# A change to a kernel

A Trainium2 kernel in Tile. Each change is traced through the code before it is run; then its result is given, and at the end why.

## The inputs

The reference program's inputs, by name, type and shape:

~~~text
x: float32 [2, 512, 1024]
ctx_4096: float32 [2, 1024, 1024]
L0_attn_Wq: float32 [1024, 1024]
L0_attn_Wk: float32 [1024, 256]
L0_attn_Wv: float32 [1024, 256]
L0_attn_Wo: float32 [1024, 1024]
L0_xattn_x1_scale: float32 [1]
L0_xattn_x1_zp: float32 [1]
L0_xattn_x2_scale: float32 [1]
L0_xattn_x2_zp: float32 [1]
L0_ffn_weight: float32 [1024, 1024]
L0_ffn_bias: float32 [1024]
~~~

## The kernel

This version passes the check below.

~~~python
from contextlib import ExitStack
import math
import concourse.bass as bass
import concourse.tile as tile
from concourse import mybir
from concourse.masks import make_identity
from concourse._compat import with_exitstack
F32 = mybir.dt.float32
F16 = mybir.dt.float16
BF16 = mybir.dt.bfloat16
I32 = mybir.dt.int32
I16 = mybir.dt.int16
U8 = mybir.dt.uint8
AF = mybir.ActivationFunctionType
ALU = mybir.AluOpType
AX = mybir.AxisListType
PSUM = bass.MemoryType.PSUM
ET = mybir.EngineType
ORDERED = {ET.PE, ET.Activation, ET.DVE, ET.Pool}
B, T, D = 2, 512, 1024
T_ = T
LEAD = 5
ZERO, LN0, LN1, LNP, LNQ = 51.0, 2.5, 18.0, 3.3, 3.4
V0T = (22, 24, 26, 28)
XT = (-9, -8, -7, -6)
V1T = (39, 43, 47, 50)
WD = 1.05
ZB = 36
MB = -12
LNH = (1, 0)
NS = 12
AW, R0, RA, RH, RL = 8.0, 8.9, 11.6, 12.8, 13.9
TB, TC = 19.0, 35.0
SPL, TRN, ROW = 11.3, 12.2, 12.5
PVT = (9.6, 10.8, 12.2, 13.0)
ADD = ((1, 13.0), (2, 15.9), (3, 18.0))
SUM = 21.3
FIN = (22.0, 22.7, 25.0, 26.0, 28.0, 28.9, 30.0)
NT = T // 128
KT = D // 128
NH, NKV, HD = 32, 8, 32
GS = NH // NKV
EPS = 1e-5
NEG = -3.0e38
@with_exitstack
def layer_kernel(
    ctx: ExitStack,
    tc: tile.TileContext,
    x: bass.AP,
    cx: bass.AP,
    wq: bass.AP,
    wk: bass.AP,
    wv: bass.AP,
    wo: bass.AP,
    s1: bass.AP,
    z1: bass.AP,
    s2: bass.AP,
    z2: bass.AP,
    fwt: bass.AP,
    fb: bass.AP,
    cosd: bass.AP,
    sind: bass.AP,
    out: bass.AP,
):
    nc = tc.nc
    V, A, G, PE = nc.vector, nc.scalar, nc.gpsimd, nc.tensor
    A.preload_act_table_set("natural_log_exp_and_others")
    cnt = [0]
    def mk(pool, shape, dt, tag, **k):
        cnt[0] += 1
        return pool.tile(list(shape), dt, tag=tag, name=f"{tag}_{cnt[0]}", **k)
    const = ctx.enter_context(tc.tile_pool(name="const", bufs=1))
    small = ctx.enter_context(tc.tile_pool(name="small", bufs=4))
    big = ctx.enter_context(tc.tile_pool(name="big", bufs=1))
    ps_s = ctx.enter_context(tc.tile_pool(name="ps_s", bufs=2, space=PSUM))
    ps_t = ctx.enter_context(tc.tile_pool(name="ps_t", bufs=2, space=PSUM))
    ps_v = ctx.enter_context(tc.tile_pool(name="ps_v", bufs=3, space=PSUM))
    ps_a = ctx.enter_context(tc.tile_pool(name="ps_a", bufs=1, space=PSUM))
    rawp = ctx.enter_context(tc.tile_pool(name="rawp", bufs=4))
    wp = ctx.enter_context(tc.tile_pool(name="wp", bufs=6))
    identf = mk(const, [128, 128], F32, "identf")
    make_identity(nc, identf)
    ident16 = mk(const, [128, 128], F16, "ident16")
    V.tensor_copy(ident16, identf)
    identb = mk(const, [128, 128], BF16, "identb")
    V.tensor_copy(identb, identf)
    ones = mk(const, [128, 128], F32, "ones")
    V.memset(ones, 1.0)
    onesb = mk(const, [128, 128], BF16, "onesb")
    V.memset(onesb, 1.0)
    nmask = mk(const, [128, 128], BF16, "nmask")
    V.memset(nmask, 0.0)
    G.affine_select(nmask, nmask, pattern=[[-1, 128]], compare_op=ALU.is_ge, fill=NEG, base=0, channel_multiplier=1)
    cosb = mk(const, [128, T], F32, "cosb")
    sinb = mk(const, [128, T], F32, "sinb")
    ctxT = [mk(big, [128, 2, KT, T], F16, f"ctx{b}") for b in range(B)]
    def rstd_of(mv, n=128):
        v = mk(small, [128, 1], F32, "rs_v")
        V.tensor_scalar(v, mv[:, 1:2], EPS, None, ALU.add)
        ln = mk(small, [128, 1], F32, "rs_ln")
        A.activation(ln, v, AF.Ln)
        y = mk(small, [128, 1], F32, "rs_y")
        A.activation(y, ln, AF.Exp, scale=-0.5)
        t = mk(small, [128, 1], F32, "rs_t")
        V.tensor_tensor(t, y, y, ALU.mult)
        V.scalar_tensor_tensor(t, t, -0.5, v, ALU.mult, ALU.mult)
        r = mk(small, [128, 1], F32, "rs_r")
        V.scalar_tensor_tensor(r, t, 1.5, y, ALU.add, ALU.mult)
        return r
    def stats(xt):
        st = mk(small, [128, 2, 6], F32, "bnst")
        for i in range(2):
            V.bn_stats(st[:, i, :], xt[:, i * 512:(i + 1) * 512])
        mv = mk(small, [128, 2], F32, "bnmv")
        V.bn_aggr(mv, st)
        return mv, rstd_of(mv)
    def wload(src):
        sv = src.rearrange("(k p) n -> p k n", p=128)
        raws = []
        for h in range(2):
            raw = mk(rawp, [128, 4, 256], F32, "raw")
            nc.sync.dma_start(out=raw, in_=sv[:, 4 * h:4 * h + 4, :])
            raws.append(raw)
        return raws
    def wsplit_at(T, src, wf, done, n=128, dt=1.0, eng=None, lo_t=None, lead=5.0):
        st = {}
        kk = 512 // n
        np_ = KT // kk
        def load():
            if n == 256:
                st["raws"] = wload(src())
            else:
                raw = mk(rawp, [128, KT, n], F32, "raw")
                nc.sync.dma_start(out=raw, in_=src().rearrange("(k p) n -> p k n", p=128))
                st["raws"] = [raw]
        def raw_(i):
            m = np_ // len(st["raws"])
            return st["raws"][i // m][:, (i % m) * kk:(i % m + 1) * kk, :]
        def out_(j, i):
            return st["w"][j][:, i * kk:(i + 1) * kk, :]
        def square(i):
            if i == 0:
                st["w"] = wf()
                st["ss"] = mk(small, [128, np_], F32, f"w_ss{np_}", bufs=2)
            A.activation(out_(0, i), raw_(i), AF.Square, accum_out=st["ss"][:, i:i + 1])
        def total():
            st["tot"] = mk(ps_s, [128, 512], F32, "s")
            PE.matmul(st["tot"][:, 0:np_], lhsT=ones, rhs=st["ss"], start=True, stop=True)
        def clamp():
            n2 = st["n2"] = mk(small, [128, 1], F32, "w_n2", bufs=2)
            V.tensor_reduce(n2, st["tot"][:, 0:np_], AX.X, ALU.add)
            V.tensor_scalar(n2, n2, 1e-36, 1e38, ALU.max, ALU.min)
        def root():
            ln = mk(small, [128, 1], F32, "w_ln", bufs=2)
            A.activation(ln, st["n2"], AF.Ln)
            st["p"] = mk(small, [128, 1], F32, "w_p", bufs=2)
            A.activation(st["p"], ln, AF.Exp, scale=-0.5)
        def power():
            cnt[0] += 1
            p2 = st["p2"] = const.tile([128, 1], F32, tag=f"w_p2_{cnt[0]}", name=f"w_p2_{cnt[0]}")
            V.tensor_scalar(p2.bitcast(I32), st["p"].bitcast(I32), 0x7F800000, None, ALU.bitwise_and)
            st["sg"] = mk(small, [128, 1], F32, "w_sg", bufs=2)
            V.tensor_scalar(st["sg"], p2, 16384.0, None, ALU.mult)
            done(p2)
        def high(i):
            if eng is None:
                A.activation(out_(0, i), raw_(i), AF.Copy, scale=st["sg"])
            elif eng is V:
                V.tensor_scalar(out_(0, i), raw_(i), st["sg"], None, ALU.mult)
            else:
                G.tensor_scalar(raw_(i), raw_(i), st["sg"], 1.0, ALU.mult, ALU.mult)
                V.tensor_copy(out_(0, i), raw_(i))
        def low(i):
            if eng is G:
                G.tensor_tensor(out_(1, i), raw_(i), out_(0, i), ALU.subtract)
            else:
                V.scalar_tensor_tensor(out_(1, i), raw_(i), st["sg"], out_(0, i), ALU.mult, ALU.subtract)
        at_(T - lead, load)
        for i in range(np_):
            at_(T + dt * i, lambda i=i: square(i))
        e = T + dt * (np_ - 1)
        at_(e + dt + 0.4, total)
        at_(e + dt + 0.6, clamp)
        at_(e + dt + 0.9, root)
        at_(e + dt + 1.2, power)
        for i in range(np_):
            at_(e + dt + 1.5 + dt * i, lambda i=i: high(i))
            at_(e + dt + 2.1 + dt * i if lo_t is None else lo_t[i], lambda i=i: low(i))
    def mm3(ps, wh, wl, ah, al, kt, nk, wside):
        pairs = ((wh, ah), (wl, ah), (wh, al)) if wside else ((ah, wh), (al, wh), (ah, wl))
        for i, (l, r) in enumerate(pairs):
            PE.matmul(ps, lhsT=l, rhs=r, start=(kt == 0 and i == 0), stop=(kt == nk - 1 and i == 2))
    ev = []
    def at_(t, fn):
        ev.append((t, len(ev), fn))
    def flush(end=None):
        todo = sorted((e for e in ev if end is None or e[0] < end), key=lambda v: v[:2])
        ev[:] = [e for e in ev if end is not None and e[0] >= end]
        for _, _, fn in todo:
            fn()
    woT = []
    so = [None] * 4
    def wo_prep(T, h, c, lo_t=None):
        n = 2 * h + c
        cs = slice(c * 256, (c + 1) * 256)
        def half():
            if len(woT) == h:
                woT.append(mk(xnp, [128, 2, KT, 512], F16, "big16"))
            return woT[h][:, 0, :, cs], woT[h][:, 1, :, cs]
        def done(p):
            s = so[n] = const.tile([128, 1], F32, tag=f"so{n}", name=f"so{n}")
            V.tensor_tensor(s, p, wsc["v"], ALU.mult)
            V.reciprocal(s, s)
            V.tensor_scalar(s, s, 2.0 ** -24, None, ALU.mult)
        wsplit_at(T, lambda: wo[:, n * 256:(n + 1) * 256], half, done, n=256, lo_t=lo_t)
    wsc = {}
    sc = mk(const, [128, 4], F32, "sc")
    inv = mk(const, [128, 2], F32, "inv")
    cc = mk(const, [128, 2], F32, "cc")
    cu = mk(const, [128, 2], U8, "cu")
    rr = mk(const, [128, 2], F32, "rr")
    ncc = mk(const, [128, 2], F32, "ncc")
    s12 = mk(const, [128, 4], F32, "s12")
    def scalars():
        for i, a in enumerate((s1, z1, s2, z2)):
            nc.sync.dma_start(out=sc[:, i:i + 1], in_=a.partition_broadcast(128))
        for i in range(2):
            V.reciprocal(inv[:, i:i + 1], sc[:, 2 * i:2 * i + 1])
            V.tensor_copy(cu[:, i:i + 1], sc[:, 2 * i + 1:2 * i + 2])
            V.tensor_copy(cc[:, i:i + 1], cu[:, i:i + 1])
            V.tensor_tensor(rr[:, i:i + 1], sc[:, 2 * i + 1:2 * i + 2], cc[:, i:i + 1], ALU.subtract)
        V.tensor_scalar(ncc, cc, -1.0, None, ALU.mult)
        V.tensor_tensor(s12[:, 0:1], sc[:, 0:1], sc[:, 2:3], ALU.mult)
        V.scalar_tensor_tensor(s12[:, 1:2], rr[:, 0:1], -1.0, s12[:, 0:1], ALU.mult, ALU.mult)
        V.scalar_tensor_tensor(s12[:, 2:3], rr[:, 1:2], -1.0, s12[:, 0:1], ALU.mult, ALU.mult)
        V.tensor_tensor(s12[:, 3:4], rr[:, 0:1], rr[:, 1:2], ALU.mult)
        V.scalar_tensor_tensor(s12[:, 3:4], s12[:, 3:4], float(D), s12[:, 0:1], ALU.mult, ALU.mult)
    NTI = B * NT
    x2s = {}
    tl_st = [{} for _ in range(NTI)]
    def wo_half(i, h, T=None, pool=None, tag="v", wd=WD):
        b, tt = divmod(i, NT)
        st = tl_st[i]
        cols = slice(tt * 128, (tt + 1) * 128)
        pool = ps_v if pool is None else pool
        def begin():
            if h == 0:
                if b == 0:
                    st["x1"] = mk(wp, [128, D], F32, "w_hl")
                else:
                    if tt == 0:
                        x2s[b] = mk(big, [128, NT, D], F32, "ctx0")
                    st["x1"] = x2s[b][:, tt, :]
                nc.sync.dma_start(out=st["x1"], in_=x[b, cols, :])
        def mm(k):
            if k == 0:
                st["ps", h] = mk(pool, [128, 512], F32, tag)
            mm3(st["ps", h], woT[h][:, 0, k, :], woT[h][:, 1, k, :], ctxT[b][:, 0, k, cols], ctxT[b][:, 1, k, cols], k, KT, False)
        def evac():
            for j in range(2):
                js = slice(h * 512 + j * 256, h * 512 + (j + 1) * 256)
                V.scalar_tensor_tensor(st["x1"][:, js], st["ps", h][:, j * 256:(j + 1) * 256], so[2 * h + j], st["x1"][:, js], ALU.mult, ALU.add)
        if T is None:
            begin()
            for k in range(KT):
                mm(k)
            evac()
            return
        at_(T - 4, begin)
        for k in range(KT):
            at_(T + wd * k, lambda k=k: mm(k))
        at_(T + wd * KT, evac)
    def t_wo(i):
        b, tt = divmod(i, NT)
        st = tl_st[i]
        if "x1" not in st:
            for h in range(2):
                wo_half(i, h)
        st["rt"] = mk(const, [128, 1], F32, f"rt{i}")
        mv, r = stats(st["x1"])
        a1 = mk(small, [128, 2], F32, "a1")
        V.tensor_tensor(a1[:, 0:1], r, inv[:, 0:1], ALU.mult)
        V.tensor_tensor(a1[:, 1:2], mv[:, 0:1], a1[:, 0:1], ALU.mult)
        V.tensor_tensor(a1[:, 1:2], sc[:, 1:2], a1[:, 1:2], ALU.subtract)
        q1u = mk(t1, [128, D], U8, "q8", bufs=2)
        V.tensor_scalar(q1u, st["x1"], a1[:, 0:1], a1[:, 1:2], ALU.mult, ALU.add)
        q1 = mk(t1, [128, D], BF16, "q16", bufs=2)
        rs = mk(small, [128, 1], F32, "rsum")
        A.activation(q1, q1u, AF.Identity, bias=ncc[:, 0:1], accum_out=rs)
        V.tensor_scalar(st["rt"], rs, s12[:, 2:3], s12[:, 3:4], ALU.mult, ALU.add)
        tp = mk(ps_s, [128, KT, 128], BF16, "s")
        for k in range(KT):
            PE.transpose(tp[:, k, :], q1[:, k * 128:(k + 1) * 128], identb)
        if i % 2 == 0:
            st["q1T2"] = mk(wp, [128, 2, KT, 128], BF16, "w_hl")
        st["q1T"] = tl_st[i - i % 2]["q1T2"][:, i % 2]
        A.activation(st["q1T"], tp, AF.Copy)
    xnp = ctx.enter_context(tc.tile_pool(name="xnp", bufs=2))
    with ExitStack() as at:
        kvp = at.enter_context(tc.tile_pool(name="kvp", bufs=1))
        qsp = at.enter_context(tc.tile_pool(name="qsp", bufs=4))
        rp = at.enter_context(tc.tile_pool(name="rp", bufs=2))
        pp = at.enter_context(tc.tile_pool(name="pp", bufs=2))
        kst = mk(kvp, [98, B, NKV, T], F16, "kst")
        vt = mk(kvp, [128, B, NT, NKV * HD], F32, "vt")
        xn = {}
        xts = {}
        def x_load(j):
            xt = xts[j] = mk(pp, [128, D], F32, "p1", bufs=2) if j % 4 < 2 else mk(qsp, [128, D], F32, "qst")
            b, tt = divmod(j, NT)
            nc.sync.dma_start(out=xt, in_=x[b, tt * 128:(tt + 1) * 128, :])
        def ln_at(T, b, tt):
            j = b * NT + tt
            cols = slice(tt * 128, (tt + 1) * 128)
            st = {}
            def a():
                if tt == 0:
                    xn[b] = mk(xnp, [128, 2, KT, T_], F16, "big16")
                s = mk(small, [128, 2, 6], F32, "bnst")
                for i in range(2):
                    V.bn_stats(s[:, i, :], xts[j][:, i * 512:(i + 1) * 512])
                st["mv"] = mk(small, [128, 2], F32, "bnmv")
                V.bn_aggr(st["mv"], s)
                st["v"] = mk(small, [128, 1], F32, "rs_v")
                V.tensor_scalar(st["v"], st["mv"][:, 1:2], EPS, None, ALU.add)
            def b_():
                ln = mk(small, [128, 1], F32, "rs_ln")
                A.activation(ln, st["v"], AF.Ln)
                st["y"] = mk(small, [128, 1], F32, "rs_y")
                A.activation(st["y"], ln, AF.Exp, scale=-0.5)
            def c():
                y, v = st["y"], st["v"]
                t = mk(small, [128, 1], F32, "rs_t")
                V.tensor_tensor(t, y, y, ALU.mult)
                V.scalar_tensor_tensor(t, t, -0.5, v, ALU.mult, ALU.mult)
                r = mk(small, [128, 1], F32, "rs_r")
                V.scalar_tensor_tensor(r, t, 1.5, y, ALU.add, ALU.mult)
                st["r"] = mk(small, [128, 1], F32, "r10")
                V.tensor_scalar(st["r"], r, 1024.0, None, ALU.mult)
            def d():
                V.tensor_scalar(xts[j], xts[j], st["mv"][:, 0:1], st["r"], ALU.subtract, ALU.mult)
            def e():
                st["hi"] = mk(rp, [128, D], F16, ("ro_n", "ro_y")[tt % 2], bufs=1)
                if LNH[b]:
                    A.copy(st["hi"], xts[j])
                else:
                    V.tensor_copy(st["hi"], xts[j])
            def f():
                st["lo"] = mk(pp, [128, D], F16, ("p2", "p3")[tt % 2], bufs=1)
                G.tensor_tensor(st["lo"], xts[j], st["hi"], ALU.subtract)
            def g(n):
                st["tp", n] = mk(ps_t, [128, KT, 128], F16, "t")
                for k in range(KT):
                    PE.transpose(st["tp", n][:, k, :], st[n][:, k * 128:(k + 1) * 128], ident16)
            def h(n):
                if n == "hi":
                    A.activation(xn[b][:, 0, :, cols], st["tp", n], AF.Copy)
                else:
                    V.tensor_copy(xn[b][:, 1, :, cols], st["tp", n])
            for t, fn in ((0, a), (1.4, b_), (1.6, c), (2.1, d), (2.75, e), (3.3, f), (3.4, lambda: g("hi")), (4.8, lambda: h("hi")), (5.2, lambda: g("lo")), (7.4, lambda: h("lo"))):
                at_(T + t, fn)
        def rope_mul(ps, st, i):
            if i == 0:
                st["u"] = mk(rp, [128, T_], F32, "ro_u")
                st["t"] = mk(rp, [128, T_], F32, "ro_s")
            u, t = st["u"], st["t"]
            if i == 0:
                V.tensor_tensor(t[0:64, :], ps[64:128, :], sinb[64:128, :], ALU.mult)
            elif i == 1:
                V.tensor_tensor(t[64:128, :], ps[0:64, :], sinb[0:64, :], ALU.mult)
            else:
                V.tensor_tensor(u, ps, cosb, ALU.mult)
        def rope_add(st):
            G.tensor_tensor(st["u"], st["u"], st["t"], ALU.add)
        def rope_hi(st):
            st["hl"] = mk(rp, [128, 2, T], F16, "ro_hl")
            A.copy(st["hl"][:, 0, :], st["u"])
        def rope_lo(st):
            V.tensor_tensor(st["hl"][:, 1, :], st["u"], st["hl"][:, 0, :], ALU.subtract)
        def proj_at(T, dt, b, wf, pool, tag, fin, sp=1.0, steps=None):
            st = {}
            def piece(k, i):
                if k == 0 and i == 0:
                    st["ps"] = mk(pool, [128, 512], F32, tag)
                w = wf()
                l = w[0 if i != 1 else 1][:, k, :]
                r = xn[b][:, 0 if i < 2 else 1, k, :]
                PE.matmul(st["ps"], lhsT=l, rhs=r, start=(k == 0 and i == 0), stop=(k == KT - 1 and i == 2))
            def tile_(tt):
                if tt == 0:
                    st["ps"] = mk(pool, [128, 512], F32, tag)
                w = wf()
                ts = slice(tt * 128, (tt + 1) * 128)
                for k in range(KT):
                    mm3(st["ps"][:, ts], w[0][:, k, :], w[1][:, k, :], xn[b][:, 0, k, ts], xn[b][:, 1, k, ts], k, KT, True)
            if steps:
                for tt, t in enumerate(steps):
                    at_(t, lambda tt=tt: tile_(tt))
                T = steps[-1] + 1.1 - dt * KT
            else:
                for k in range(KT):
                    for i in range(3):
                        at_(T + dt * (k + i / 3), lambda k=k, i=i: piece(k, i))
            e = T + dt * KT - AW
            for i in range(3):
                at_(e + R0 + sp * i, lambda i=i: rope_mul(st["ps"], st, i))
            d = 2 * (sp - 1)
            at_(e + d + RA, lambda: rope_add(st))
            at_(e + d + RH, lambda: rope_hi(st))
            at_(e + d + RL, lambda: rope_lo(st))
            at_(e + d + RL + 0.1, lambda: fin(st["hl"]))
        def kproj_at(T, dt, b, c, sp=1.0, steps=None):
            def fin(hl):
                gs = slice(4 * c, 4 * c + 4)
                for j in range(3):
                    nc.sync.dma_start(out=kst[32 * j:32 * j + 32, b, gs, :], in_=hl[:, j // 2, :])
            proj_at(T, dt, b, lambda: W["k", c], ps_v, "v", fin, sp, steps)
        def stage_a(T, dt, u, sp=1.0, steps=None):
            g, b = units[u]
            def fin(hl):
                qst = un[u]["qst"] = mk(qsp, [98, GS, T_], F16, "qst")
                for j in range(3):
                    nc.sync.dma_start(out=qst[32 * j:32 * j + 32, :, :], in_=hl[:, j % 2, :])
            proj_at(T, dt, b, lambda: W[g], ps_a, "a", fin, sp, steps)
        def vproj_at(T, b, tt):
            st = {}
            def mm():
                st["ps"] = mk(ps_v, [128, 512], F32, "v")
                for k in range(KT):
                    cols = slice(tt * 128, (tt + 1) * 128)
                    mm3(st["ps"][:, 0:256], W["v"][0][:, k, :], W["v"][1][:, k, :], xn[b][:, 0, k, cols], xn[b][:, 1, k, cols], k, KT, False)
            at_(T, mm)
            at_(T + 2.2, lambda: A.activation(vt[:, b, tt, :], st["ps"][:, 0:256], AF.Copy, scale=2.0 ** -14))
        def stage_b(T, u, sp=1.0):
            g, b = units[u]
            st = un[u]
            st["nm"] = None
            def tile_(j, qt, n, per, h0):
                if j == 0:
                    st["nm"] = mk(small, [128, GS, NT], F32, "nm")
                ps = st["s", j] = mk(ps_s, [128, 512], F32, "s")
                pv = ps[:, 0:per * n].rearrange("p (h n) -> p h n", n=n)
                for h in range(per):
                    PE.matmul(pv[:, h, :], lhsT=st["qst"][0:96, h0 + h, qt * 128:(qt + 1) * 128], rhs=kst[0:96, b, g, 0:n], start=True, stop=False)
                    PE.matmul(pv[:, h, n - 128:n], lhsT=identb, rhs=nmask, start=False, stop=True)
            def reduce_(j, qt, n, per, h0):
                pv = st["s", j][:, 0:per * n].rearrange("p (h n) -> p h n", n=n)
                V.tensor_reduce(st["nm"][:, h0:h0 + per, qt], pv, AX.X, ALU.max, negate=True)
            def split():
                nm = st["nm"].rearrange("p a b -> p (a b)")
                r = st["r"] = mk(small, [128, 2, GS * NT], F16, "rhl")
                V.tensor_scalar(r[:, 0, :], nm, 2.0 ** -15, None, ALU.mult)
                V.scalar_tensor_tensor(r[:, 1, :], nm, 2.0 ** -15, r[:, 0, :], ALU.mult, ALU.subtract)
            def turn():
                st["tp"] = mk(ps_s, [128, 128], F16, "s")
                PE.transpose(st["tp"][0:32, :], st["r"].rearrange("p a b -> p (a b)"), ident16)
            def rows():
                rt = mk(small, [32, 128], F16, "rt")
                A.copy(rt, st["tp"][0:32, :])
                nc.sync.dma_start(out=st["qst"][96:98, :, :], in_=rt)
            j = 0
            for qt in (3, 2, 1, 0):
                n = 128 * (qt + 1)
                per = 512 // n if qt < 2 else 1
                for h0 in range(0, GS, per):
                    a = (j, qt, n, per, h0)
                    at_(T + sp * j, lambda a=a: tile_(*a))
                    at_(T + sp * j + 0.5, lambda a=a: reduce_(*a))
                    j += 1
            e = T + (sp - 1) * j
            at_(e + SPL, split)
            at_(e + TRN, turn)
            at_(e + ROW, rows)
        def stage_c(T, u):
            g, b = units[u]
            st = un[u]
            def tile_(j, kc, q0, n, per, h0):
                ps = st["t", j] = mk(ps_t, [128, 512], F32, "t")
                sv = ps[:, 0:per * n].rearrange("p (h n) -> p h n", n=n)
                for h in range(per):
                    PE.matmul(sv[:, h, :], lhsT=kst[0:98, b, g, q0:q0 + 128], rhs=st["qst"][0:98, h0 + h, q0:T_], start=True, stop=True)
            def exp_(j, kc, q0, n, per, h0):
                if h0 == 0:
                    st["p", kc] = mk(pp, [128, GS, n], F32, f"p{kc}", bufs=2 if kc < 2 else 1)
                sv = st["t", j][:, 0:per * n].rearrange("p (h n) -> p h n", n=n)
                A.activation(st["p", kc][:, h0:h0 + per, :], sv, AF.Exp, scale=W[g, "c"])
            def select(kc):
                d = st["p", kc][:, :, 0:128]
                G.affine_select(d, d, pattern=[[0, GS], [1, 128]], compare_op=ALU.is_ge, fill=0.0, base=0, channel_multiplier=-1)
            def pv(kc):
                q0 = 128 * kc
                if kc == 0:
                    st["pv"] = mk(ps_v, [128, 512], F32, "v")
                for h in range(GS):
                    PE.matmul(st["pv"][32 * h:32 * h + 32, q0:T_], lhsT=vt[:, b, kc, 32 * g:32 * g + 32], rhs=st["p", kc][:, h, :],
                              start=(kc == 0), stop=(kc == NT - 1), tile_position=(0, 32 * h))
            def add(kc):
                q0 = 128 * kc
                G.tensor_tensor(st["p", 0][:, :, q0:T_], st["p", 0][:, :, q0:T_], st["p", kc], ALU.add)
            def sums():
                st["sp"] = mk(ps_v, [128, 512], F32, "v")
                for h in range(GS):
                    PE.matmul(st["sp"][32 * h:32 * h + 32, :], lhsT=ones[:, 0:32], rhs=st["p", 0][:, h, :], start=True, stop=True, tile_position=(0, 32 * h))
            def inv_a():
                st["cn"] = mk(rp, [128, 512], F32, "ro_n", bufs=1)
                A.activation(st["cn"], st["sp"], AF.Ln)
            def inv_b():
                st["y"] = mk(rp, [128, 512], F32, "ro_y", bufs=1)
                A.activation(st["y"], st["cn"], AF.Exp, scale=-1.0)
            def n1():
                V.tensor_tensor(st["cn"], st["sp"], st["y"], ALU.mult)
            def n2():
                V.scalar_tensor_tensor(st["y"], st["cn"], -2.0, st["y"], ALU.add, ALU.mult)
            def n3():
                V.scalar_tensor_tensor(st["cn"], st["pv"], -1.0, st["y"], ALU.mult, ALU.mult)
            def hi_():
                A.copy(ctxT[b][:, 0, g, :], st["cn"])
            def lo_():
                V.tensor_tensor(ctxT[b][:, 1, g, :], st["cn"], ctxT[b][:, 0, g, :], ALU.subtract)
            j = 0
            for kc in range(NT):
                q0 = 128 * kc
                n = T_ - q0
                per = 512 // n if kc > 1 else 1
                for h0 in range(0, GS, per):
                    a = (j, kc, q0, n, per, h0)
                    at_(T + j + 0.6, lambda a=a: tile_(*a))
                    at_(T + j + 0.9, lambda a=a: exp_(*a))
                    j += 1
            for kc, t in enumerate((4.3, 8.3, 10.3, 11.3)):
                at_(T + t, lambda kc=kc: select(kc))
            for kc, t in enumerate(PVT):
                at_(T + t, lambda kc=kc: pv(kc))
            for kc, t in ADD:
                at_(T + t, lambda kc=kc: add(kc))
            at_(T + SUM, sums)
            for d, fn in zip(FIN, (inv_a, inv_b, n1, n2, n3, hi_, lo_)):
                at_(T + d, fn)
        units = [(g, 0) for g in range(LEAD)]
        for g in range(NKV):
            units.append((g, 1))
            if g + LEAD < NKV:
                units.append((g + LEAD, 0))
        un = [{} for _ in units]
        NU = len(units)
        W = {}
        VE = None
        def v_split(T, **k):
            def tile_():
                w = mk(pp, [128, 2, KT, 256], F16, "p0")
                W["v"] = (w[:, 0], w[:, 1])
                return W["v"]
            def done(p):
                wsc["v"] = p
            wsplit_at(T, lambda: wv, tile_, done, n=256, **k)
        def k_split(T, c, **k):
            def tile_():
                if c == 0:
                    W["k"] = mk(pp, [128, 2, 2, KT, 128], F16, "p0")
                W["k", c] = (W["k"][:, c, 0], W["k"][:, c, 1])
                return W["k", c]
            def done(p):
                wsc["k", c] = p
            wsplit_at(T, lambda: wk[:, c * 128:(c + 1) * 128], tile_, done, **k)
        def q_split(T, g, **k):
            def tile_():
                w = mk(wp, [128, 2, KT, 128], F16, "w_hl")
                W[g] = (w[:, 0], w[:, 1])
                return W[g]
            def done(pq):
                cs = const.tile([128, 1], F32, tag=f"cs{g}", name=f"cs{g}")
                t = mk(small, [128, 1], F32, "cst")
                V.tensor_tensor(t, pq, wsc["k", g // 4], ALU.mult)
                V.reciprocal(cs, t)
                V.tensor_scalar(cs, cs, 2.0 ** -20 / math.sqrt(HD), None, ALU.mult)
                W[g, "c"] = cs
            wsplit_at(T, lambda: wq[:, g * 128:(g + 1) * 128], tile_, done, **k)
        Z = -ZERO
        for j in range(NT):
            at_(Z + XT[j], lambda j=j: x_load(j))
            at_(Z + 9 + 2 * j, lambda j=j: x_load(j + NT))
        def tables():
            nc.sync.dma_start(out=cosb, in_=cosd)
            nc.sync.dma_start(out=sinb, in_=sind)
        at_(Z - 5, tables)
        for b in range(B):
            for i in range(2):
                at_(Z + 25 + 2.5 * (2 * b + i), lambda b=b, i=i: G.memset(kst[96:98, b, 4 * i:4 * i + 4], 32768.0))
        for tt in range(NT):
            ln_at(Z + LN0 + LNP * tt, 0, tt)
            ln_at(Z + LN1 + LNQ * tt, 1, tt)
        k_split(Z + 3, 0, dt=0.5, lead=11.5)
        q_split(Z + 5, 0, dt=0.5, lead=12.5)
        v_split(Z + 10, dt=0.5, lead=14.5, eng=VE)
        q_split(Z + 20, 1, dt=0.5, eng=G, lead=8)
        k_split(Z + 26, 1, dt=0.5, eng=G, lead=8)
        q_split(Z + 30, 2, dt=0.5, eng=G, lead=8)
        for tt, t in enumerate(V0T):
            vproj_at(Z + t, 0, tt)
        for tt, t in enumerate(V1T):
            vproj_at(Z + t, 1, tt)
        kproj_at(0, 0.55, 0, 0, 0.5, [Z + LN0 + LNP * tt + 8.3 for tt in range(NT)])
        stage_a(0, 0.55, 0, 0.5, [Z + LN0 + LNP * tt + 8.4 for tt in range(NT)])
        stage_a(Z + 32.6, 0.55, 1, 0.5)
        stage_b(Z + ZB, 0, 0.62)
        kproj_at(Z + 37.4, 0.55, 0, 1, 0.5)
        stage_a(Z + 42, 0.55, 2, 0.5)
        kproj_at(Z + 47, 0.55, 1, 0, 0.5)
        kproj_at(-3, 0.6, 1, 1, 0.5)
        q_split(Z + 34, 3, dt=0.5, eng=G, lead=8)
        q_split(Z + 38, 4, dt=0.5, eng=G, lead=8)
        for g in range(5, NKV):
            u = units.index((g, 0))
            q_split(NS * u - TC - 10 + 0.2, g, lo_t=(NS * u - TC - 5, NS * u - TC - 4))
        for u in range(NU):
            stage_c(NS * u, u)
            if u:
                stage_b(NS * u - TC + TB + (2 if u == 1 else 0), u)
            if u > 2:
                stage_a(NS * u - TC, AW / 8, u)
        e0 = NS * units.index((NKV - 1, 0)) - TC + AW
        wo_prep(e0 + 4.2, 0, 0, lo_t=(e0 + 12, e0 + 13, e0 + 15, e0 + 17))
        wo_prep(e0 + 16.2, 0, 1, lo_t=(e0 + 24, e0 + 25, e0 + 27, e0 + 29))
        e1 = NS * (NU - 1) - TC + AW
        wo_prep(e1 + 4.2, 1, 0, lo_t=(e1 + 15, e1 + 18, e1 + 20, e1 + 22))
        wo_prep(e1 + 14.2, 1, 1, lo_t=(e1 + 27, e1 + 30, e1 + 32, e1 + 34))
        for tt in range(NT):
            wo_half(tt, 0, e1 + 3.5 + 8.9 * tt, ps_a, "a")
        for tt in range(NT):
            wo_half(tt, 1, NS * NU + 1.5 + 4.6 * tt, ps_a, "a", 0.55)
        flush(MB)
        ms = tc.manual_schedule(engines=ORDERED)
        ms.__enter__()
        flush()
        ms.__exit__(None, None, None)
    scalars()
    t1 = ctx.enter_context(tc.tile_pool(name="t1", bufs=1, reuse_waits="tile"))
    tl = ctx.enter_context(tc.tile_pool(name="tl", bufs=1, reuse_waits="tile"))
    t2 = ctx.enter_context(tc.tile_pool(name="t2", bufs=1, reuse_waits="tile"))
    q2 = []
    colt = []
    def q2_prep(b, part):
        if part == 0:
            q2.append(mk(tl, [128, KT, D], BF16, f"q2_{b}"))
        q = q2[b]
        for c in (2 * part, 2 * part + 1):
            cs = slice(c * 256, (c + 1) * 256)
            for h, raw in enumerate(wload(cx[b][:, cs])):
                u = mk(t2, [128, 4, 256], U8, "cv", bufs=2)
                V.tensor_scalar(u, raw, inv[:, 1:2], sc[:, 3:4], ALU.mult, ALU.add)
                if h:
                    A.activation(q[:, 4 * h:4 * h + 4, cs], u, AF.Identity, bias=ncc[:, 1:2])
                else:
                    G.tensor_scalar(q[:, 4 * h:4 * h + 4, cs], u, ncc[:, 1:2], 1.0, ALU.add, ALU.mult)
    def q2_cols(b):
        ct = mk(tl, [128, D], F32, "colt")
        colt.append(ct)
        for h in range(2):
            hs = slice(h * 512, (h + 1) * 512)
            ps = mk(ps_a, [128, 512], F32, "a")
            for k in range(KT):
                PE.matmul(ps, lhsT=onesb, rhs=q2[b][:, k, hs], start=(k == 0), stop=(k == KT - 1))
            A.activation(ct[:, hs], ps, AF.Copy, scale=s12[:, 1:2])
    fw = mk(tl, [128, KT, D], F16, "fw")
    bq = mk(tl, [128, D], I16, "bq")
    wmx = mk(const, [128, 2, KT], F32, "wmx")
    xmx = mk(const, [128, 2, NTI], F32, "xmx")
    lim = mk(const, [128, 2], F32, "lim")
    def over(v, scale, bias, dst, i):
        for j in range(2):
            d = mk(t2, list(v.shape), BF16, "junk")
            A.activation(d, v, AF.Relu, bias=bias, scale=scale if j == 0 else -scale, accum_out=dst[:, j, i:i + 1])
    def fw_prep(part):
        if part == 0:
            V.memset(lim[:, 0:1], -63.0)
            V.memset(lim[:, 1:2], -2048.0)
            fbt = mk(rawp, [128, D], F32, "raw")
            nc.sync.dma_start(out=fbt, in_=fb.partition_broadcast(128))
            V.tensor_scalar(bq, fbt, 256.0, None, ALU.mult)
        for c in (2 * part, 2 * part + 1):
            cs = slice(c * 256, (c + 1) * 256)
            for h, raw in enumerate(wload(fwt[:, cs])):
                w16 = mk(t2, [128, 4, 256], I16, "cw", bufs=2)
                V.tensor_scalar(w16, raw, 256.0, None, ALU.mult)
                over(raw, 256.0, lim[:, 0:1], wmx, 2 * c + h)
                if h:
                    A.copy(fw[:, 4 * h:4 * h + 4, cs], w16)
                else:
                    G.tensor_copy(fw[:, 4 * h:4 * h + 4, cs], w16)
    def t_xa(i):
        b, tt = divmod(i, NT)
        st = tl_st[i]
        if i == 0:
            x2s[b] = mk(tl, [128, NT, D], F32, "x2s0")
        x2 = st["x2"] = x2s[b][:, tt, :]
        G.tensor_scalar(st["x1"], st["x1"], st["rt"], 1.0, ALU.add, ALU.mult)
        G.tensor_tensor(st["x1"], st["x1"], colt[b], ALU.add)
        for h in range(2):
            hs = slice(h * 512, (h + 1) * 512)
            ps = mk(ps_t, [128, 512], F32, "t")
            for k in range(KT):
                PE.matmul(ps, lhsT=st["q1T"][:, k, :], rhs=q2[b][:, k, hs], start=(k == 0), stop=(k == KT - 1))
            V.scalar_tensor_tensor(x2[:, hs], ps, s12[:, 0:1], st["x1"][:, hs], ALU.mult, ALU.add)
        mv, r = stats(x2)
        r8 = mk(small, [128, 1], F32, "r8")
        V.tensor_scalar(r8, r, 256.0, None, ALU.mult)
        xq = mk(t1, [128, D], I16, "q8", bufs=2)
        V.tensor_scalar(xq, x2, mv[:, 0:1], r8, ALU.subtract, ALU.mult)
        xf = mk(t1, [128, D], F16, "q16", bufs=2)
        A.copy(xf, xq)
        tp = mk(ps_s, [128, KT, 128], F16, "s")
        for k in range(KT):
            PE.transpose(tp[:, k, :], xf[:, k * 128:(k + 1) * 128], ident16)
        st["xqT"] = mk(t2, [128, KT, 128], F16, "xqT", bufs=2)
        A.activation(st["xqT"], tp, AF.Copy)
        over(xq, 1.0, lim[:, 1:2], xmx, i)
    def t_ffn(i):
        b, tt = divmod(i, NT)
        st = tl_st[i]
        ot = mk(rawp, [128, D], F32, "raw")
        for h in range(2):
            hs = slice(h * 512, (h + 1) * 512)
            ps = mk(ps_v, [128, 512], F32, "v") if h else mk(ps_a, [128, 512], F32, "a")
            for k in range(KT):
                PE.matmul(ps, lhsT=st["xqT"][:, k, :], rhs=fw[:, k, hs], start=(k == 0), stop=(k == KT - 1))
            o1 = mk(t2, [128, 512], I16, "o1", bufs=2)
            A.activation(o1, ps, AF.Copy, scale=2.0 ** -8, bias=-255.0 / 512.0)
            V.tensor_tensor(o1, o1, bq[:, hs], ALU.add)
            V.scalar_tensor_tensor(ot[:, hs], o1, 2.0 ** -8, st["x2"][:, hs], ALU.mult, ALU.add)
            if i == NTI - 1:
                nc.sync.dma_start(out=out[b, tt * 128:(tt + 1) * 128, hs], in_=ot[:, hs])
        if i < NTI - 1:
            nc.sync.dma_start(out=out[b, tt * 128:(tt + 1) * 128, :], in_=ot)
    q2_prep(0, 0)
    q2_prep(0, 1)
    for i in range(4):
        t_wo(i)
    q2_cols(0)
    t_wo(4)
    fw_prep(0)
    t_xa(0)
    t_wo(5)
    fw_prep(1)
    t_xa(1)
    t_wo(6)
    q2_prep(1, 0)
    t_xa(2)
    t_ffn(0)
    t_wo(7)
    q2_prep(1, 1)
    t_xa(3)
    t_ffn(1)
    q2_cols(1)
    for i in range(4, NTI + 2):
        if i < NTI:
            t_xa(i)
        t_ffn(i - 2)
    fl = mk(small, [128, 2], F32, "fl")
    V.tensor_reduce(fl[:, 0:1], wmx, AX.XY, ALU.max)
    V.tensor_reduce(fl[:, 1:2], xmx, AX.XY, ALU.max)
    V.tensor_scalar(fl, fl, 0.0, None, ALU.is_gt)
    fp = mk(ps_a, [128, 512], F32, "a")
    PE.matmul(fp[:, 0:2], lhsT=ones, rhs=fl, start=True, stop=True)
    fi = mk(small, [128, 1], I32, "fi")
    fs = mk(small, [128, 1], F32, "fs")
    V.tensor_reduce(fs, fp[:, 0:2], AX.X, ALU.add)
    V.tensor_copy(fi, fs)
    wide = nc.values_load(fi[0:1, 0:1], min_val=0, max_val=256)
    with tc.If(wide > 0):
        wh = mk(tl, [128, KT, D], BF16, "q2_0")
        wl = mk(tl, [128, KT, D], BF16, "q2_1")
        sA = mk(xnp, [128, 8, 512], F32, "big16")
        sB = mk(xnp, [128, 4, D], BF16, "big16")
        def wrap24(v, t, n=24):
            m = 2.0 ** n
            V.tensor_scalar(t, v, m / 2, -m, ALU.is_ge, ALU.mult)
            V.tensor_tensor(v, v, t, ALU.add)
            V.tensor_scalar(t, v, -m / 2, m, ALU.is_lt, ALU.mult)
            V.tensor_tensor(v, v, t, ALU.add)
        for c in range(4):
            cs = slice(c * 256, (c + 1) * 256)
            for h, raw in enumerate(wload(fwt[:, cs])):
                w16 = mk(t1, [128, D], I16, "q8", bufs=2)
                V.tensor_scalar(w16, raw.rearrange("p a b -> p (a b)"), 256.0, None, ALU.mult)
                ks = slice(4 * h, 4 * h + 4)
                r = mk(t2, [128, D], I16, "cw", bufs=2)
                V.tensor_scalar(r, w16, 2.0 ** -8, None, ALU.mult)
                rv_, wv_ = r.rearrange("p (a b) -> p a b", b=256), w16.rearrange("p (a b) -> p a b", b=256)
                V.tensor_copy(wh[:, ks, cs], rv_)
                V.scalar_tensor_tensor(wl[:, ks, cs], rv_, -256.0, wv_, ALU.mult, ALU.add)
        for i in range(NTI):
            b, tt = divmod(i, NT)
            x2 = x2s[b][:, tt, :]
            mv, r = stats(x2)
            r8 = mk(small, [128, 1], F32, "r8")
            V.tensor_scalar(r8, r, 256.0, None, ALU.mult)
            xq = mk(t1, [128, D], I16, "q8", bufs=2)
            V.tensor_scalar(xq, x2, mv[:, 0:1], r8, ALU.subtract, ALU.mult)
            xr_ = mk(t2, [128, D], I16, "cw", bufs=2)
            V.tensor_scalar(xr_, xq, 2.0 ** -8, None, ALU.mult)
            V.tensor_copy(sB[:, 0, :], xr_)
            V.scalar_tensor_tensor(sB[:, 1, :], xr_, -256.0, xq, ALU.mult, ALU.add)
            for j in range(2):
                tp = mk(ps_s, [128, KT, 128], BF16, "s")
                for k in range(KT):
                    PE.transpose(tp[:, k, :], sB[:, j, k * 128:(k + 1) * 128], identb)
                A.activation(sB[:, 2 + j, :], tp.rearrange("p a b -> p (a b)"), AF.Copy)
            ot = mk(rawp, [128, D], F32, "raw")
            for h in range(2):
                hs = slice(h * 512, (h + 1) * 512)
                acc = []
                for n, (j, w) in enumerate(((0, wh), (0, wl), (1, wh), (1, wl))):
                    ps = mk(ps_v, [128, 512], F32, "v") if n < 2 else mk(ps_t, [128, 512], F32, "t")
                    for k in range(KT):
                        PE.matmul(ps, lhsT=sB[:, 2 + j, k * 128:(k + 1) * 128], rhs=w[:, k, hs], start=(k == 0), stop=(k == KT - 1))
                    acc.append(ps)
                S, L, t, d = sA[:, 0, :], sA[:, 1, :], sA[:, 2, :], sA[:, 3, :]
                ri = sA[:, 4, :].bitcast(I32)
                V.tensor_scalar(ri, acc[0], 2.0 ** -16, None, ALU.mult)
                V.tensor_copy(S, ri)
                V.scalar_tensor_tensor(S, S, -65536.0, acc[0], ALU.mult, ALU.add)
                wrap24(S, t, 16)
                V.scalar_tensor_tensor(S, S, 256.0, acc[1], ALU.mult, ALU.add)
                wrap24(S, t)
                V.tensor_copy(L, acc[2])
                wrap24(L, t)
                V.tensor_tensor(S, S, L, ALU.add)
                wrap24(S, t)
                V.tensor_scalar(ri, acc[3], 2.0 ** -8, None, ALU.mult)
                V.tensor_copy(L, ri)
                V.scalar_tensor_tensor(d, L, -256.0, acc[3], ALU.mult, ALU.add)
                V.tensor_scalar(d, d, 0.0, None, ALU.is_lt)
                V.tensor_tensor(L, L, d, ALU.subtract)
                V.tensor_tensor(S, S, L, ALU.add)
                wrap24(S, t)
                o1 = mk(t2, [128, 512], I16, "o1", bufs=2)
                V.tensor_copy(o1, S)
                V.tensor_tensor(o1, o1, bq[:, hs], ALU.add)
                V.scalar_tensor_tensor(ot[:, hs], o1, 2.0 ** -8, x2[:, hs], ALU.mult, ALU.add)
            nc.sync.dma_start(out=out[b, tt * 128:(tt + 1) * 128, :], in_=ot)
def kernel(**inputs):
    import numpy as np
    import concourse.bacc as bacc
    from concourse.bass_utils import run_bass_kernel_spmd as run
    inv_freq = (np.float32(1.0) / np.power(np.float32(500000.0), np.arange(0, HD, 2, dtype=np.float32) / np.float32(HD))).astype(np.float32)
    freqs = (np.arange(T, dtype=np.float32)[:, None] * inv_freq[None, :]).astype(np.float32)
    cos = np.cos(freqs).T.astype(np.float32)
    sin = np.sin(freqs).T.astype(np.float32)
    down = np.float32(2.0 ** -14)
    cos_t = np.repeat(np.concatenate([cos, cos], 0), 4, axis=0) * down
    sin_t = np.repeat(np.concatenate([sin, -sin], 0), 4, axis=0) * down
    by_dim = lambda w: np.ascontiguousarray(np.asarray(w).reshape(D, -1, 4, HD).transpose(0, 1, 3, 2).reshape(D, -1))
    f = lambda n: np.ascontiguousarray(inputs[n])
    arrs = [
        ("x", f("x")), ("ctx", f("ctx_4096")), ("wq", by_dim(inputs["L0_attn_Wq"])), ("wk", by_dim(inputs["L0_attn_Wk"])), ("wv", f("L0_attn_Wv")),
        ("wo", f("L0_attn_Wo")), ("s1", f("L0_xattn_x1_scale")), ("z1", f("L0_xattn_x1_zp")), ("s2", f("L0_xattn_x2_scale")),
        ("z2", f("L0_xattn_x2_zp")), ("fwt", np.ascontiguousarray(np.asarray(inputs["L0_ffn_weight"]).T)), ("fb", f("L0_ffn_bias")),
        ("cos", cos_t), ("sin", sin_t),
    ]
    nc = bacc.Bacc("TRN2", target_bir_lowering=False, num_devices=1)
    arrays, args = {}, []
    for n, a in arrs:
        arrays[f"in_{n}_dram"] = a
        args.append(nc.dram_tensor(f"in_{n}_dram", a.shape, mybir.dt.from_np(a.dtype), kind="ExternalInput").ap())
    args.append(nc.dram_tensor("out_0_dram", (B, T, D), F32, kind="ExternalOutput").ap())
    with tile.TileContext(nc, schedule_with_timeline_sim=True) as tc:
        layer_kernel(tc, *args)
    r = run(nc, [arrays], core_ids=[0])
    return r.results[0]["out_0_dram"]
~~~

## The check

Each version is built for the chip and then run in the instruction-level simulator with its race detector on. The run must end, and the outputs must be finite and agree with the reference within bounds. A version can fail by a data race, a semaphore race, a deadlock, NaN or inf, wrong values, a read of memory that it has not written, or a refusal by the build. The simulator fills memory that was never written with NaN and refuses most reads of bytes that still belong to an earlier tile. Tile gives a tile its slot at its first write; tiles of one tag take their slots in the order in which the code first writes them, while other ready work may be reordered; a deadlock over slots is found when the kernel is built.

## Change 1, to the kernel above

~~~diff
--- before.py
+++ after.py
@@ -27,6 +27,9 @@
 WD = 1.05
 ZB = 36
 MB = -12
+LAG = 3
+XFD = 4
+QF = 42
 LNH = (1, 0)
 NS = 12
 AW, R0, RA, RH, RL = 8.0, 8.9, 11.6, 12.8, 13.9
@@ -609,9 +612,10 @@
         kproj_at(-3, 0.6, 1, 1, 0.5)
         q_split(Z + 34, 3, dt=0.5, eng=G, lead=8)
         q_split(Z + 38, 4, dt=0.5, eng=G, lead=8)
-        for g in range(5, NKV):
+        q_split(Z + QF, 5, dt=0.5, eng=G, lead=8)
+        for g in range(6, NKV):
             u = units.index((g, 0))
-            q_split(NS * u - TC - 10 + 0.2, g, lo_t=(NS * u - TC - 5, NS * u - TC - 4))
+            q_split(NS * u - TC - 10 + 0.2, g, lo_t=(NS * u - TC - 4, NS * u - TC - 1))
         for u in range(NU):
             stage_c(NS * u, u)
             if u:
@@ -707,11 +711,16 @@
         xq = mk(t1, [128, D], I16, "q8", bufs=2)
         V.tensor_scalar(xq, x2, mv[:, 0:1], r8, ALU.subtract, ALU.mult)
         xf = mk(t1, [128, D], F16, "q16", bufs=2)
-        A.copy(xf, xq)
+        if i >= XFD:
+            V.tensor_copy(xf, xq)
+        else:
+            A.copy(xf, xq)
         tp = mk(ps_s, [128, KT, 128], F16, "s")
         for k in range(KT):
             PE.transpose(tp[:, k, :], xf[:, k * 128:(k + 1) * 128], ident16)
-        st["xqT"] = mk(t2, [128, KT, 128], F16, "xqT", bufs=2)
+        if i % 2 == 0:
+            st["xqT2"] = mk(wp, [128, 2, KT, 128], F16, "w_hl")
+        st["xqT"] = tl_st[i - i % 2]["xqT2"][:, i % 2]
         A.activation(st["xqT"], tp, AF.Copy)
         over(xq, 1.0, lim[:, 1:2], xmx, i)
     def t_ffn(i):
@@ -745,16 +754,16 @@
     t_wo(6)
     q2_prep(1, 0)
     t_xa(2)
-    t_ffn(0)
     t_wo(7)
     q2_prep(1, 1)
     t_xa(3)
-    t_ffn(1)
+    t_ffn(0)
     q2_cols(1)
-    for i in range(4, NTI + 2):
+    for i in range(4, NTI + LAG):
         if i < NTI:
             t_xa(i)
-        t_ffn(i - 2)
+        if i - LAG > 0:
+            t_ffn(i - LAG)
     fl = mk(small, [128, 2], F32, "fl")
     V.tensor_reduce(fl[:, 0:1], wmx, AX.XY, ALU.max)
     V.tensor_reduce(fl[:, 1:2], xmx, AX.XY, ALU.max)
~~~

### Trace

1. Hunks in order.
 - Constants LAG=3, XFD=4, QF=42.
 - `q_split(Z + QF, 5, dt=0.5, eng=G, lead=8)` moves the group 5 weight split earlier and onto Pool; it touches tags `raw`, `w_hl`, `s` and the small tags.
 - The loop now covers g=6,7 with a later `lo_t`.
 - In `t_xa`, `xf` is made by VectorE for i>=4.
 - `xqT` moves from tag `xqT` in `t2` to a paired tile of tag `w_hl` in `wp` (6 slots).
 - `t_ffn(0)` and `t_ffn(1)` move later and the loop lags by 3.

2. The units list by index: 0–4 are (0..4,0); 5=(0,1); 6=(5,0); 7=(1,1); 8=(6,0); 9=(2,1); 10=(7,0); 11..15=(3..7,1). Z=-51, so QF lands at -9. `load` runs at -17, before MB=-12 and thus in the first flush; `square` at -9 and -8.5 lies in the manually ordered part.

3. Is what the early q5 needs available? `done` reads `wsc["k", 5 // 4]`, key ("k",1). `k_split(Z + 26, 1, ...)` sets it in `power` at Z+26+0.5+0.5+1.2=Z+28.2; q5's `power` is at Z+44.2. The key exists and is written first. `W[5]` is read by `stage_a` of u=6 at 72-35=37, long after the lows at Z+45.1 and Z+45.6, that is -5.9 and -5.4.

4. Slots of `raw` (4). Load order: k0, q0, v (two), q1, k1, q2, q3, q4, q5. When q5 loads at Z+34 in code order, q2's last `low` was at Z+33.6 and k1's at Z+29.6. Live tiles are q3 and q4, so a slot is available from earlier work.

5. Slots of `s` (2) in the ordered region. `stage_b(Z + ZB, 0, 0.62)` has eleven tiles; j=10 is written at Z+42.2 and reduced at Z+42.7. q5's `total` is at Z+43.4 and `clamp` at Z+43.6. `turn` falls at e+12.2 with e=Z+36-0.38*11=Z+31.82, so Z+44.02. Both slots are free at `total`, and each holder is drained before a third is needed. The order forced on PE and VectorE has no backward edge. `w_sg`, `w_n2`, `w_p` have two buffers; q4's last low is at Z+41.6, before q5's `power`.

6. The Pool path: `high` scales `raw` in place on Pool, VectorE copies to fp16, then Pool subtracts. All operands are in SBUF, and the scale is a power of two, so the hi/lo pair keeps the same meaning as the former path for q5. Tile tracks both Pool's read-back of `raw` and the cross-engine read.

7. `lo_t` for g=6 (u=8): T=51.2, `high` at 54.7 and 55.7, lows at 57 and 60, `stage_a` at 61. For g=7: T=75.2, highs at 78.7 and 79.7, lows at 81 and 84, `stage_a` at 85. Low(1) covers k=4..7 and still precedes the first read. `st["sg"]` has to survive to 84; the next `w_sg` is wo_prep's, after 97. No late write results.

8. `w_hl` during attention: q0–q4 take five slots, q5 the sixth at -9. q6 at 51.2 needs q0, last read by u=5 in 25–33. q7 at 75.2 needs q1, last read by u=7 in 49–57. The x1 tiles begin at 152.5, 161.4, 170.3 and 179.2, after q2..q5 are done (u=9, 11, 12, 13, the latest ending at 129). Size: [128,2,8,128] at 2 bytes is 4096 bytes, equal to x1 and q1T2; the slot does not grow, and `t2` loses two tiles of 2048 bytes.

9. The tail is the real question: does the new `w_hl` user exhaust six slots in a cycle? Code order of first writes: x1_0..3, q1T2_0 (t_wo(0)), q1T2_2 (t_wo(2)), q1T2_4 (t_wo(4)), xqT2_0 (t_xa(0)), q1T2_6 (t_wo(6)), xqT2_2 (t_xa(2)), xqT2_4, xqT2_6.
 - After t_wo(3) six are live: x1_0..3, q1T2_0, q1T2_2.
 - q1T2_4 must wait for x1_0, whose last reader is the `V.scalar_tensor_tensor(x2[:, hs], ...)` in t_xa(0). That work needs q1T2_0, q2[0], `colt`, and `ps_t`, none behind q1T2_4, so it is ready work and may go ahead.
 - xqT2_0 then needs a seventh tile's room: the next release is x1_1, together with q1T2_0, after t_xa(1) forms x2. That text comes after the blocked copy.

10. Does t_xa(1) up to x2 depend on xqT2_0? Its inputs are x1_1, `rt1`, `colt[0]`, q1T2_0 half 1, q2[0] and tag `t` of `ps_t`. The `t` tiles of t_xa(0) are emptied by VectorE before the stalled copy matters. The stalled copy holds one `s` tile, `tp`; t_wo(5) needs another `s`, which is the slot of t_wo(4)'s `tp`, drained once q1T2_4 has x1_0's slot. The x2 part of t_xa(1) uses no `s`, no `q8`, no `q16`. ScalarE's `over` for i=0 reads `xq` and is independent. So x1_1 and q1T2_0 come free, xqT2_0 takes one and q1T2_6 the other. No cycle.

11. Continue. xqT2_2 needs x1_2, released inside t_xa(2) before its own `xqT` copy. After t_xa(3), x1_3 and q1T2_2 are free; live are q1T2_4, xqT2_0, q1T2_6, xqT2_2. xqT2_4 takes one. xqT2_0 dies after t_ffn(1), in the i=4 trip, so xqT2_6 has room at i=6.

12. Coverage of `t_ffn`: t_ffn(0) explicit; the loop range(4, 11) calls i-3 = 1..7. All eight run once, each after its t_xa (i=4 runs t_xa(4), t_ffn(1); i=7 runs t_xa(7), t_ffn(4); i=10 runs t_ffn(7)). `tl_st[i - i % 2]["xqT2"]` exists for odd i, because the even t_xa ran earlier. Each half is written in full before its matmuls read it.

13. Other neighbours. `ot` now takes `raw` after q2_prep(1,1)'s loads, which VectorE consumes unaided. `colt[1]` (one slot) waits for t_xa(3)'s read of `colt[0]`; t_ffn(0) does not touch it. `ps_a` goes from t_ffn(0) to q2_cols(1), each evacuated. `V.tensor_copy(xf, xq)` is int16 to fp16 in SBUF. The VectorE page says compute is fp32 internally, exact below 2^24; magnitudes above 2048 may round to fp16 as before and are still flagged by `over`. The `If` block uses `x2s`, not `xqT`.

14. Weighing: q5's move fits its buffers, the lows precede their readers, and every tile is processed once. The riskiest new access is the first write of xqT2_0 into the full `w_hl` tag. It closes with `V.scalar_tensor_tensor(x2[:, hs], ps, s12[:, 0:1], st["x1"][:, hs], ...)` of t_xa(1), which frees x1_1 without needing anything blocked. The remaining doubt is a slot cycle through the scheduler's reordering. The forecast is a pass.

Verdict before the run: it passes the check (chance of passing: 86 in 100).

### Result

The version passed the check.

## Why change 1 passed

A near version produced NaN or inf:

~~~text
output 0 (2, 512, 1024): relative error nan (under 2e-2 is asked for); farthest at (0, 128, 0): nan for -14.535911560058594; 131072 of 1048576 elements are not finite
~~~

From that version to this one:

~~~diff
--- before.py
+++ after.py
@@ -28,5 +28,5 @@
 ZB = 36
 MB = -12
-LAG = 2
+LAG = 3
 XFD = 4
 QF = 42
~~~

The easiest place to break is the new pairing of calls in the tail. `t_ffn(1)` is no longer called by name; only `t_ffn(0)` is. Every other output tile depends on `for i in range(4, NTI + LAG):` with `if i - LAG > 0:` and `t_ffn(i - LAG)`. With LAG = 3, i runs from 4 to 10 and the calls are `t_ffn(1)` to `t_ffn(7)`. Together with the named `t_ffn(0)`, all eight tiles are written.

With LAG = 2, i runs from 4 to 9 and the calls are `t_ffn(2)` to `t_ffn(7)`. Tile 1 is never stored: b = 0, tt = 1, rows 128 to 255. That is 128 × 1024 = 131072 elements, starting at (0, 128, 0), exactly the message's count and place. The simulator fills unwritten memory with NaN, so those rows stay NaN. The rule comes from the code's loop arithmetic and the check's stated fill.

The slot question for `w_hl` closes separately: t_xa(1) forms its x2 from x1_1 without needing xqT2_0, so a slot comes free.

On a chip. No chip run of this version is shown, and a pass in the simulator leaves that open.

The trace in hindsight. The forecast was right. Step 12 decided it: it counted range(4, 11) as 1 to 7 plus the named `t_ffn(0)`, which is what the near version breaks, though the trace did not single it out as the riskiest place.

Step 13 is false where it says "which VectorE consumes unaided": the conversion writes `u`, tag `cv` with bufs=2, so a third conversion waits until ScalarE or Pool has read an earlier `u`. Nothing there depends on `ot`, so the conclusion stands.

The pass settles for the build the doubt of step 14 about a slot cycle in `w_hl`.

To carry over. When a software-pipelined loop's lag becomes a constant and some prologue calls are moved or removed, list the indices from the prologue and the loop together and check that each output tile is stored once.
